# A change to a kernel

A Trainium2 kernel in raw Bass. Each change is traced through the code before it is run; then its result is given, and at the end why.

## The inputs

The reference program's inputs, by name, type and shape:

~~~text
x: float32 [8192, 128]
adj: int32 [8192, 8192]
L1_gnn_W: float32 [128, 128]
L1_gnn_a: float32 [256, 1]
L2_gnn_W: float32 [128, 128]
L2_gnn_a: float32 [256, 1]
L3_gnn_W: float32 [128, 128]
L3_gnn_a: float32 [256]
~~~

## The kernel

This version passes the check below. Parts that the changes do not touch are left out, as marked.

~~~python
from contextlib import ExitStack
import concourse.bass as bass
from concourse import mybir
F32 = mybir.dt.float32
BF16 = mybir.dt.bfloat16
FP8 = mybir.dt.float8e4
I32 = mybir.dt.int32
U32 = mybir.dt.uint32
U8 = mybir.dt.uint8
ALU = mybir.AluOpType
ACT = mybir.ActivationFunctionType
AXX = mybir.AxisListType.X
P = 128
N = 8192
F = 128
T = N // P
HALF = N // 2
SEG = 128
NSEG = N // SEG
SLOTS = 64
GROUPS = 4
PER = SLOTS // GROUPS
CI = 512
NC = N // CI
TC = CI // P
TRB = 8
HT = HALF // P // TRB
BIG = 3.0e38
EPS = 1e-5
THR = 1e-4
QJ = T // 4
WR = 4
def hold(eng, sem, value):
    eng.wait_ge(sem, value)
    if not isinstance(value, int):
        eng.sem_inc(SPARE[0], 1)
SPARE = []
SEMS = []
class Phase:
    def __init__(self, nc):
        self.nc, self.all = nc, []
    def __enter__(self):
        SEMS[:] = [self.take]
        return self
    def take(self, name):
        self.all.append(self.nc.alloc_semaphore(name=name))
        return self.all[-1]
    def __exit__(self, *_):
        self.nc.all_engine_barrier()
        self.nc.clear_and_free_semaphores(self.all)
        self.nc.all_engine_barrier()
class Steps:
    def __init__(self, eng, sem, base=0):
        self.eng, self.sem, self.base, self.n = eng, sem, base, 0
    def did(self, ins):
        self.n += 1
        ins.then_inc(self.sem, 1)
    def settle(self):
        self.eng.wait_ge(self.sem, self.base + self.n)
    def do(self, ins):
        self.did(ins)
        self.settle()
class Tally:
    def __init__(self, eng, sem, start=0):
        self.eng, self.sem, self.n = eng, sem, 0
        self.reg = eng.alloc_register(f"tally_{sem.name}")
        eng.reg_mov(self.reg, start)
    def wait(self, n=1):
        self.eng.reg_add(self.reg, self.reg, n)
        hold(self.eng, self.sem, self.reg)
    def did(self, ins):
        self.n += 1
        ins.then_inc(self.sem, 1)
    def settle(self):
        n, self.n = self.n, 0
        self.wait(n)
    def do(self, ins):
        self.did(ins)
        self.settle()
def neighbour_max(nc, x, adj, mask_t, nm, deg, consts):
    ident_b, iota_b, segbase, = consts
    with ExitStack() as ctx:
        sb = lambda n, s, d: ctx.enter_context(nc.sbuf_tensor(n, s, d))
        sem = SEMS[0]
        adjb = sb("adjb", [P, 2, HALF], I32)
        maskb = sb("maskb", [P, 2, HALF], BF16)
        localb = sb("localb", [P, 2, HALF], BF16)
        stage = sb("stage", [P, T, CI], FP8)
        ring = sb("ring", [P, GROUPS, PER * F], F32)
        top = sb("top", [P, NSEG, 8], F32)
        keys = sb("keys", [P, NSEG * 8], F32)
        srt = sb("srt", [P, SLOTS], F32)
        pad = sb("pad", [P, SLOTS], F32)
        junk = sb("junk", [P, SLOTS], F32)
        idx = sb("idx", [P, 2, SLOTS], U32)
        part = sb("part", [P, GROUPS, F], F32)
        found = sb("found", [P, T], F32)
        degh = sb("degh", [P, T, 2], F32)
        miss = sb("miss", [P, T], F32)
        missed = sb("missed", [P, 1], F32)
        missed_all = sb("missed_all", [P, 1], F32)
        flag = sb("flag", [P, 1], I32)
        tp = [ctx.enter_context(nc.psum_tensor(f"tp{i}", [P, TRB, P], BF16)) for i in range(4)]
        adj_in = [sem("adj_in0"), sem("adj_in1")]
        mask_ready = sem("mask_ready")
        local_made = sem("local_made")
        transposed = sem("transposed")
        evacuated = sem("evacuated")
        stage_out = sem("stage_out")
        dve_step = sem("dve_step")
        idx_ready = sem("idx_ready")
        gathered = [sem(f"gathered{g}") for g in range(GROUPS)]
        ring_used = sem("ring_used")
        missed_ready = sem("missed_ready")
# ... lines 115 to 119 left out
        fb_step = sem("fb_step")
        nm_done = sem("nm_done")
        block = ctx.enter_context(nc.Block())
        x_rows = x
        lim = ring[:, :, :].rearrange("p g n -> p (g n)")
        FJ = 64
        xb = stage[:, :, :].rearrange("p a b -> p (a b)").bitcast(F32)
        tmp = adjb[:, :, :].rearrange("p h n -> p (h n)").bitcast(F32)
        @block.sync
        def _(sp):
            for h in range(2):
                sp.dma_start(adjb[:, h, :], adj[0:P, h * HALF:(h + 1) * HALF]).then_inc(adj_in[h], 16)
            with sp.Fori(1, T) as t:
                for h in range(2):
                    hold(sp, mask_ready, t * 2 - 1 + h)
                    sp.dma_start(adjb[:, h, :], adj[bass.ds(t * P, P), h * HALF:(h + 1) * HALF]).then_inc(adj_in[h], 16)
            sp.wait_ge(flag_ready, 1)
            more = sp.value_load(flag[0:1, 0:1], min_val=0, max_val=1)
            with sp.If(more != 0):
                with sp.Fori(0, T) as t:
                    hold(sp, fb_adj_used, t + 1)
                    sp.dma_start(adjb[:, :, :].rearrange("p h n -> p (h n)"), adj[bass.ds(t * P, P), :]).then_inc(fb_adj, 16)
                    with sp.Fori(0, N // FJ) as s:
                        hold(sp, fb_step, (t * (N // FJ) + s) * 3 + 1)
                        sp.dma_start(
                            xb[:, :].rearrange("p n -> p n"),
                            x_rows[bass.ds(s * FJ, FJ), :].rearrange("j f -> (j f)").partition_broadcast(P),
                        ).then_inc(fb_x, 16)
        @block.gpsimd
        def _(pool):
            with pool.Fori(0, T // 2) as it:
                for k in range(2):
                    hold(pool, idx_ready, it * 2 + k + 1)
                    for g in range(GROUPS):
                        hold(pool, ring_used, (it * 2 + k) * GROUPS + g + 1)
                        for s in range(PER):
                            pool.indirect_dma_start(
                                ring[:, g, s * F:(s + 1) * F], None, x_rows,
                                bass.IndirectOffsetOnAxis(ap=idx[:, k, g * PER + s:g * PER + s + 1], axis=0),
                            ).then_inc(gathered[g], 16)
            pool.wait_ge(missed_ready, 1)
            nc.gpsimd.partition_all_reduce(missed_all[:, :], missed[:, :], P, bass.bass_isa.ReduceOp.max).then_inc(missed_shared, 1)
        @block.scalar
        def _(act):
            act.sem_inc(evacuated, 4)
            act.sem_inc(stage_out, 16)
            with act.Fori(0, T // TC) as it:
                for k in range(TC):
                    t = it * TC + k
                    for h in range(2):
                        hold(act, adj_in[h], (t + 1) * 16)
                        hold(act, local_made, t * 2 + h + 1)
                        hold(act, transposed, t * 8 + (h + 1) * HT)
                        nc.scalar.activation(maskb[:, h, :], adjb[:, h, :], ACT.Sign,
                                             accum_out=degh[:, bass.ds(t, 1), h]).then_inc(mask_ready, 1)
                    if k == 0:
                        hold(act, stage_out, (it + 1) * 16)
                    for b in range(2 * HT):
                        hold(act, transposed, t * 8 + 8 + b + 1)
                        nc.scalar.activation(stage[:, b * TRB:(b + 1) * TRB, k * P:(k + 1) * P],
                                             tp[b % 4][:, :, :], ACT.Copy, saturate=False).then_inc(evacuated, 1)
                hold(act, evacuated, 4 + (it + 1) * 8 * TC)
                act.dma_start(mask_t[bass.ds(it, 1), :, :].rearrange("c p n -> p (c n)"),
                              stage[:, :, :].rearrange("p a b -> p (a b)").bitcast(U8)).then_inc(stage_out, 16)
            act.wait_ge(stage_out, (NC + 1) * 16)
        @block.tensor
        def _(pe):
            pe.sem_inc(transposed, 8)
            with pe.Fori(0, T) as t:
                for h in range(2):
                    pe.wait_ge(mask_ready, t * 2 + h + 1)
                    for b in range(HT):
                        pe.wait_ge(evacuated, t * 8 + h * HT + b + 1)
                        for i in range(TRB):
                            j = (b * TRB + i) * P
                            last = nc.tensor.transpose(tp[(h * HT + b) % 4][:, i, :], maskb[:, h, j:j + P], ident_b[:, :])
                        last.then_inc(transposed, 1)
        @block.vector
        def _(dve):
            dve.sem_inc(local_made, 2)
            dve.sem_inc(ring_used, GROUPS)
            steps = Tally(dve, dve_step)
            def extract(t, k):
                for h in range(2):
                    hold(dve, mask_ready, t * 2 + h + 1)
                    nc.vector.tensor_tensor(
                        out=localb[:, h, :].rearrange("p (s c) -> p s c", c=SEG),
                        in0=maskb[:, h, :].rearrange("p (s c) -> p s c", c=SEG),
                        in1=iota_b[:, :].unsqueeze(1).to_broadcast([P, NSEG // 2, SEG]),
                        op=ALU.mult).then_inc(local_made, 1)
                for h in range(2):
                    hold(dve, local_made, t * 2 + h + 3)
                    for s in range(NSEG // 2):
                        last = nc.vector.max(out=top[:, h * (NSEG // 2) + s, :], in_=localb[:, h, s * SEG:(s + 1) * SEG])
                steps.do(last)
                flat = top[:, :, :].rearrange("p s e -> p (s e)")
                steps.do(nc.vector.scalar_tensor_tensor(out=keys[:, :], in0=flat, scalar=0.0, in1=segbase[:, :], op0=ALU.is_gt, op1=ALU.mult))
                steps.do(nc.vector.tensor_tensor(out=keys[:, :], in0=keys[:, :], in1=flat, op=ALU.add))
                for r in range(SLOTS // 8):
                    steps.do(nc.vector.max(out=srt[:, 8 * r:8 * r + 8], in_=keys[:, :]))
                    steps.do(nc.vector.match_replace(out=keys[:, :], in_to_replace=srt[:, 8 * r:8 * r + 8], in_values=keys[:, :], imm_value=0.0))
                steps.did(nc.vector.tensor_scalar(junk[:, :], srt[:, :], 0.0, 0.0, ALU.is_gt, ALU.add, accum_out=found[:, bass.ds(t, 1)]))
                steps.do(nc.vector.tensor_scalar(pad[:, :], srt[:, :], 0.0, srt[:, 0:1], ALU.is_equal, ALU.mult))
                steps.do(nc.vector.tensor_tensor(out=pad[:, :], in0=pad[:, :], in1=srt[:, :], op=ALU.max))
                steps.did(nc.vector.tensor_scalar(idx[:, k % 2, :], pad[:, :], -1.0, 0.0, ALU.add, ALU.max))
                steps.settle()
                dve.sem_inc(idx_ready, 1)
            def reduce(t):
                for g in range(GROUPS):
                    hold(dve, gathered[g], (t + 1) * 16 * PER)
                    nc.vector.tensor_reduce(part[:, g, :], ring[:, g, :].rearrange("p (k f) -> p f k", f=F), axis=AXX,
                                            op=ALU.max).then_inc(ring_used, 1)
                hold(dve, ring_used, (t + 2) * GROUPS)
                nc.vector.tensor_reduce(nm[:, bass.ds(t, 1), :].rearrange("p o f -> p (o f)"), part[:, :, :].rearrange("p g f -> p f g"), axis=AXX,
                                        op=ALU.max).then_inc(dve_step, 1)
                steps.n += 1
                steps.settle()
            extract(0, 0)
            with dve.Fori(0, T // 2 - 1) as it:
                for k in range(2):
                    extract_at = it * 2 + k + 1
                    extract(extract_at, k + 1)
                    reduce(it * 2 + k)
            extract(T - 1, T - 1)
            reduce(T - 2)
            reduce(T - 1)
            steps.settle()
            dve.wait_ge(mask_ready, 2 * T)
            steps.do(nc.vector.tensor_tensor(out=deg[:, :], in0=degh[:, :, 0], in1=degh[:, :, 1], op=ALU.add))
            steps.do(nc.vector.tensor_tensor(out=miss[:, :], in0=deg[:, :], in1=found[:, :], op=ALU.not_equal))
            nc.vector.tensor_reduce(missed[:, :], miss[:, :], axis=AXX, op=ALU.max).then_inc(missed_ready, 1)
            dve.wait_ge(missed_shared, 1)
            nc.vector.tensor_copy(flag[:, :], missed_all[:, :]).then_inc(flag_ready, 1)
            dve.wait_ge(flag_ready, 1)
            dve.wait_ge(stage_out, (NC + 1) * 16)
            more = dve.value_load(flag[0:1, 0:1], min_val=0, max_val=1)
            with dve.If(more != 0):
# ... lines 257 to 259 left out
                with dve.Fori(0, T) as t:
                    hold(dve, fb_adj, (t + 1) * 16)
                    nc.vector.tensor_scalar(lim, adjb[:, :, :].rearrange("p h n -> p (h n)"), 0.0, 2.0, ALU.not_equal, ALU.mult).then_inc(nm_done, 1)
                    hold(dve, nm_done, t * 3 + 1)
                    nc.vector.tensor_scalar(lim, lim, -1.0, BIG, ALU.add, ALU.mult).then_inc(nm_done, 1)
                    nc.vector.memset(part[:, 0, :], -BIG).then_inc(nm_done, 1)
                    hold(dve, nm_done, t * 3 + 3)
                    with dve.Fori(0, chunks) as s:
# ... lines 268 to 272 left out
                        hold(dve, fb_step, n + 1)
                        nc.vector.tensor_reduce(part[:, 1, :], tmp.rearrange("p (j f) -> p f j", f=F), axis=AXX, op=ALU.max).then_inc(fb_step, 1)
                        hold(dve, fb_step, n + 2)
                        nc.vector.tensor_tensor(out=part[:, 0, :], in0=part[:, 0, :], in1=part[:, 1, :], op=ALU.max).then_inc(fb_step, 1)
                        hold(dve, fb_step, n + 3)
                    nc.vector.tensor_copy(nm[:, bass.ds(t, 1), :].rearrange("p o f -> p (o f)"), part[:, 0, :]).then_inc(fb_adj_used, 1)
                    hold(dve, fb_adj_used, t + 2)
def first_norm(nc, x, X, deg, has, stats):
    with ExitStack() as ctx:
        sem = SEMS[0]
        bn = ctx.enter_context(nc.sbuf_tensor("bn0", [P, T, 6], F32))
        xin = ctx.enter_context(nc.sbuf_tensor("xin", [P, T, F], F32))
        x_in, step, bn_done, ag_done = sem("x_in"), sem("step0"), sem("bn_done"), sem("ag_done")
        block = ctx.enter_context(nc.Block())
        @block.sync
        def _(sp):
            sp.dma_start(xin[:, :, :], x.rearrange("(t p) f -> p t f", p=P)).then_inc(x_in, 16)
        @block.vector
        def _(dve):
            s = Steps(dve, step)
            s.do(nc.vector.tensor_scalar(has[:, :], deg[:, :], 1.0, None, ALU.min))
            s.do(nc.vector.tensor_tensor(out=X[:, :, :], in0=X[:, :, :], in1=has[:, :].unsqueeze(2).to_broadcast([P, T, F]), op=ALU.mult))
            dve.wait_ge(x_in, 16)
            s.do(nc.vector.tensor_tensor(out=X[:, :, :], in0=X[:, :, :], in1=xin[:, :, :], op=ALU.add))
            for t in range(T):
                nc.vector.bn_stats(bn[:, t, :], X[:, t, :]).then_inc(bn_done, 1)
            dve.wait_ge(bn_done, T)
            for t in range(T):
                nc.vector.bn_aggr(stats[:, t, :], bn[:, t, :]).then_inc(ag_done, 1)
            dve.wait_ge(ag_done, T)
# ... lines 303 to 305 left out
    s.do(nc.vector.tensor_tensor(out=X[:, :, :], in0=X[:, :, :], in1=stats[:, :, 0].unsqueeze(2).to_broadcast([P, T, F]), op=ALU.subtract))
    dve.wait_ge(sqrt_done, 1)
    s.do(nc.vector.reciprocal(rstd[:, :], rstd[:, :]))
    s.do(nc.vector.tensor_tensor(out=X[:, :, :], in0=X[:, :, :], in1=rstd[:, :].unsqueeze(2).to_broadcast([P, T, F]), op=ALU.mult))
def attention_layer(nc, layer, W, a_src, a_dst, mask_t, X, has, stats, rstd, ident, lastrow, nhd, dest):
    cut = layer == 1
    with ExitStack() as ctx:
        sb = lambda n, s, d: ctx.enter_context(nc.sbuf_tensor(f"{n}_{layer}", s, d))
        names = [0]
        def sem(n):
            names[0] += 1
            return SEMS[0](f"{n}_{layer}")
        XT = sb("XT", [P, N], F32)
        GX = sb("GX", [P, T, F], F32)
        Wn = sb("Wn", [P, F], F32)
        WT = sb("WT", [P, F], F32)
# ... lines 322 to 327 left out
        D = sb("D", [P, 1], F32)
        nb = sb("nb", [P, 3], F32)
        E = sb("E", [P, T], F32)
        G = sb("G", [P, T], F32)
# ... lines 332 to 336 left out
        banks = [ctx.enter_context(nc.psum_tensor(f"bank{i}_{layer}", [P, 512], F32)) for i in range(8)]
        with ExitStack() as pctx:
            psem = lambda n: SEMS[0](f"{n}_{layer}")
            if cut:
                B = pctx.enter_context(nc.sbuf_tensor("B_1", [P, T], F32))
                rest = pctx.enter_context(nc.sbuf_tensor("rest_1", [P, T], F32))
# ... lines 343 to 349 left out
            NG = T // 4
            @block.sync
            def _(sp):
                sp.dma_start(Wn[:, :], W).then_inc(w_in, 16)
                sp.dma_start(A3[:, 0:1], a_src).then_inc(w_in, 16)
                sp.dma_start(A3[:, 1:2], a_dst).then_inc(w_in, 16)
            @block.gpsimd
            def _(pool):
                pool.wait_ge(dm_sb, 1)
                nc.gpsimd.partition_all_reduce(D[:, :], dm[:, :], P, bass.bass_isa.ReduceOp.max).then_inc(d_all, 1)
            @block.tensor
            def _(pe):
                pe.wait_ge(w_in, 48)
                nc.tensor.transpose(banks[4][:, 0:P], Wn[:, :], ident[:, :]).then_inc(wt_ps, 1)
                pe.wait_ge(wt_sb, 2)
                nc.tensor.matmul(banks[5][:, 0:3], WT[:, :], A3[:, :], start=True, stop=True).then_inc(u_ps, 1)
                if not cut:
                    pe.wait_ge(cm_sb, 1)
                    nc.tensor.matmul(banks[7][:, 0:F], cm[:, :], Wn[:, :], start=True, stop=True).then_inc(wa_ps, 1)
                pe.wait_ge(x_ready, 1)
                for g in range(NG):
                    if g >= 4:
                        pe.wait_ge(ev, g - 3)
                    for k in range(4):
                        last = nc.tensor.transpose(banks[g % 4][:, k * P:(k + 1) * P], X[:, 4 * g + k, :], ident[:, :])
                    last.then_inc(tr, 1)
                pe.wait_ge(u_sb, 2)
                pe.wait_ge(ev, NG)
                for t in range(T):
                    last = nc.tensor.matmul(banks[6][:, 3 * t:3 * t + 3], XT[:, t * P:(t + 1) * P], U3[:, :], start=True, stop=True)
                last.then_inc(sd_ps, 1)
                if not cut:
                    pe.wait_ge(mean_sb, 1)
                    nc.tensor.matmul(banks[4][0:1, 0:F], zc[:, :], Wn[:, :], start=True, stop=True).then_inc(mean_ps, 1)
            @block.scalar
            def _(act):
                act.wait_ge(act_sqrt, 1)
                nc.scalar.activation(rstd[:, :], rstd[:, :], ACT.Sqrt).then_inc(sqrt_done, 1)
                for g in range(NG):
                    act.wait_ge(tr, g + 1)
                    nc.scalar.activation(XT[:, g * CI:(g + 1) * CI], banks[g % 4][:, :], ACT.Copy).then_inc(ev, 1)
                act.wait_ge(nb_sb, 1)
                nc.scalar.activation(E[:, :], sdh[:, :, 1], ACT.Exp, bias=nb[:, 0:1], scale=0.8).then_inc(egb, 1)
                nc.scalar.activation(G[:, :], sdh[:, :, 1], ACT.Exp, bias=nb[:, 1:2], scale=0.2).then_inc(egb, 1)
                if cut:
                    nc.scalar.activation(B[:, :], sdh[:, :, 1], ACT.Exp, bias=nb[:, 2:3]).then_inc(egb, 1)
# ... lines 396 to 443 left out
                    s.do(nc.vector.tensor_scalar(dest["kg"][:, :, 3:6], dest["km"][:, :, 3:6], -1.0, None, ALU.mult))
                    s.do(nc.vector.tensor_copy(dest["km"][:, :, 6], v))
# ... lines 446 to 478 left out
        PO = CI // 2
        made = [0]
        def chunks(eng, chunk, end, say_last=False):
            chunk(0, 0, True)
            with eng.Fori(0, NC // 2 - 1) as it:
                chunk(it * 2 + 1, 1, False)
                chunk(it * 2 + 2, 0, False)
            if say_last:
                chunk(NC - 1, 1, False, True)
            else:
                chunk(NC - 1, 1, False)
            end(NC - 1, 1)
        @block.sync
        def _(sp):
            def load(c, b, k):
                src = mask_t[bass.ds(c, 1), :, :].rearrange("c p (t n) -> p (c t) n", n=CI)
                sp.dma_start(m[:, b, k * QJ:(k + 1) * QJ, :].bitcast(U8), src[:, k * QJ:(k + 1) * QJ, :]).then_inc(mask_in[b][k], 16)
            for b in range(2):
                for k in range(4):
                    load(b, b, k)
            with sp.Fori(0, NC // 2 - 1) as it:
                for b in range(2):
                    for k in range(4):
                        hold(sp, w_made, (it * 2 + b) * T + (k + 1) * QJ)
                        load(it * 2 + b + 2, b, k)
        if not cut:
            @block.gpsimd
            def _(pool):
                def load(c, b):
                    pool.dma_start(nhc[0:1, b, :], nhd[:, bass.ds(c * CI, CI)]).then_inc(nh_in[b], 16)
                for b in range(2):
                    load(b, b)
                with pool.Fori(0, NC // 2 - 1) as it:
                    for b in range(2):
                        hold(pool, post_ps, it * 2 + b + 1)
                        load(it * 2 + b + 2, b)
        @block.tensor
        def _(pe):
            def row_terms(c):
                if cut:
                    pe.wait_ge(rep_used, c + 1)
                nc.tensor.matmul(banks[7][:, :], Urep[:, :], XT[:, bass.ds(c * CI, CI)], start=True, stop=True).then_inc(z_ps, 1)
            def post(c, b):
                if not cut:
                    pe.wait_ge(nh_in[b], (c - b + 2) * 8)
                pe.wait_ge(num_ready, c + 1)
                pe.wait_ge(post_used, c + 1)
                for k in range(TC):
                    out = hb[k // 2]
                    o = (k % 2) * PO
                    lhs = num[:, k * P:(k + 1) * P]
                    if cut:
                        last = nc.tensor.matmul(out[:, o:o + F], lhs, Wn[:, :], start=True, stop=True)
                    else:
                        nc.tensor.matmul(out[:, o:o + F + 1], lhs, Wa[:, :], start=True, stop=False)
                        last = nc.tensor.matmul(out[:, o:o + F + 1], nhc[0:1, b, k * P:(k + 1) * P], mrow[0:1, :], start=False, stop=True)
                last.then_inc(post_ps, 1)
            def chunk(c, b, first, last_chunk=False):
                if first:
                    row_terms(0)
                if cut:
                    for j in range(T):
                        if j == 24 and not first:
                            post(c - 1, 1 - b)
                        g_in_order.wait()
                        nc.tensor.matmul(banks[4][0:8, :], dest["kg"][:, j, :], u[:, j % 4, :], start=(j == 0), stop=False)
                        nc.tensor.matmul(banks[4][0:8, :], dest["km"][:, j, :], m[:, b, j, :], start=False, stop=(j == T - 1)).then_inc(g_used, 1)
                    pe.wait_ge(den_sb, c + 1)
                    pe.wait_ge(z_made, c + 1)
                    for k in range(3):
                        last = nc.tensor.matmul(banks[5 + k][:, :], dest["sel"][0:8, k, :], den7[:, :], start=True, stop=True)
                    last.then_inc(rep_ps, 1)
                for j in range(T):
                    if j == 8 and not first and not cut:
                        post(c - 1, 1 - b)
                    if j == 32 and not last_chunk:
                        row_terms(c + 1)
                    w_in_order.wait()
                    last = nc.tensor.matmul(acc[b][:, :], GX[:, j, :], w[:, j % WR, :], start=(j == 0), stop=(j == T - 1))
                    last.then_inc(w_used, 1)
            w_in_order = Tally(pe, w_made)
            g_in_order = Tally(pe, g_made) if cut else None
            chunks(pe, chunk, post, True)
        @block.scalar
        def _(act):
            def take(c, b):
                hold(act, w_used, WR + (c + 1) * T)
                hold(act, num_used, c + 1)
                if not cut:
                    nc.scalar.activation(num[:, :], acc[b][:, :], ACT.Copy).then_inc(num_ready, 1)
            def expo(c):
                hold(act, mn_done, c + 1)
                nc.scalar.activation(ex[:, :, :], ex[:, :, :], ACT.Exp).then_inc(ex_done, 1)
            def chunk(c, b, first):
                hold(act, q_used, c + 1)
                hold(act, z_ps, c + 1)
                nc.scalar.activation(z[:, b, :], banks[7][:, :], ACT.Relu, bias=D[:, 0:1]).then_inc(z_made, 1)
                hold(act, z_made, c + 1)
                nc.scalar.activation(qb[:, b, :], z[:, b, :], ACT.Exp, scale=-0.8).then_inc(q_ready, 1)
                if cut:
                    if not first:
                        expo(c - 1)
                    hold(act, g_used, 4 + (c + 1) * T)
                    nc.scalar.activation(den7[:, :], banks[4][0:8, :], ACT.Copy).then_inc(den_sb, 1)
                    hold(act, chain, c * 8 + 3)
                    nc.scalar.activation(theta[:, :], den[:, :], ACT.Ln, scale=THR).then_inc(ln_done, 1)
                    hold(act, chain, c * 8 + 8)
                    nc.scalar.activation(theta[:, :], theta[:, :], ACT.Exp).then_inc(th_done, 1)
                elif not first:
                    take(c - 1, 1 - b)
                    expo(c - 1)
            def end(c, b):
                if not cut:
                    take(c, b)
                expo(c)
            chunks(act, chunk, end)
# ... lines 595 to 671 left out
                    def keep(j):
                        nc.vector.scalar_tensor_tensor(out=u[:, j % 4, :], in0=theta[:, :], scalar=E[:, j:j + 1], in1=m[:, b, j, :],
                                                       op0=ALU.is_le, op1=ALU.mult).then_inc(u_made, 1)
# ... lines 675 to 693 left out
            def wait_of(c, b):
                return (c - b + 2) * 8
# ... lines 696 to 699 left out
            chunks(dve, chunk, end)
def program(nc, x, adj, W1, a1, W2, a2, W3, a3, out):
    mask_t = nc.dram_tensor("mask_t", [NC, P, T * CI], U8, kind="Internal").ap()
    nhd = nc.dram_tensor("nhd", [1, N], F32, kind="Internal").ap()
    with ExitStack() as ctx:
        SPARE[:] = [ctx.enter_context(nc.semaphore("spare"))]
        sb = lambda n, s, d: ctx.enter_context(nc.sbuf_tensor(n, s, d))
        X = sb("X", [P, T, F], F32)
        ident = sb("ident", [P, P], F32)
        lastrow = sb("lastrow", [P, P], F32)
        deg = sb("deg", [P, T], F32)
        has = sb("has", [P, T], F32)
        nohas = sb("nohas", [P, T], F32)
        nhT = sb("nhT", [T, P], F32)
        stats = sb("stats", [P, T, 2], F32)
        rstd = sb("rstd", [P, T], F32)
        kg = sb("kg", [P, T, 8], BF16)
        km = sb("km", [P, T, 8], BF16)
        sel = sb("sel", [8, 3, P], F32)
        with Phase(nc), ExitStack() as c0:
            sb0 = lambda n, s, d: c0.enter_context(nc.sbuf_tensor(n, s, d))
            ident_b = sb0("ident_b", [P, P], BF16)
            iota_i = sb0("iota_i", [P, NSEG * 8], I32)
            iota_b = sb0("iota_b", [P, SEG], BF16)
            segbase = sb0("segbase", [P, NSEG * 8], F32)
            with ExitStack() as c1:
                made, used, again = (SEMS[0](n) for n in ("made", "used", "again"))
                block = c1.enter_context(nc.Block())
                @block.gpsimd
                def _(pool):
                    s = Steps(pool, made)
                    s.do(nc.gpsimd.memset(ident[:, :], 0.0))
                    s.do(nc.gpsimd.affine_select(out=ident[:, :], in_=ident[:, :], compare_op=ALU.not_equal, fill=1.0, base=0, pattern=[[-1, P]], channel_multiplier=1))
                    s.do(nc.gpsimd.memset(lastrow[:, :], 0.0))
                    s.do(nc.gpsimd.affine_select(out=lastrow[:, :], in_=lastrow[:, :], compare_op=ALU.not_equal, fill=1.0, base=-(P - 1), pattern=[[0, P]], channel_multiplier=1))
                    s.do(nc.gpsimd.iota(iota_i[:, 0:SEG], pattern=[[1, SEG]], base=1, channel_multiplier=0))
                    pool.wait_ge(used, 2)
                    s.do(nc.gpsimd.iota(iota_i[:, :], pattern=[[SEG, NSEG], [0, 8]], base=0, channel_multiplier=0))
                    s.do(nc.gpsimd.memset(sel[:, :, :], 1.0))
                    for k in range(3):
                        s.do(nc.gpsimd.affine_select(out=sel[:, k, :], in_=sel[:, k, :], compare_op=ALU.is_ge, fill=0.0, base=-3 * k, pattern=[[0, P]], channel_multiplier=1))
                        hi = (2, 5, 6)[k]
                        s.do(nc.gpsimd.affine_select(out=sel[:, k, :], in_=sel[:, k, :], compare_op=ALU.is_ge, fill=0.0, base=hi, pattern=[[0, P]], channel_multiplier=-1))
                @block.vector
                def _(dve):
                    dve.wait_ge(made, 5)
                    nc.vector.tensor_copy(ident_b[:, :], ident[:, :]).then_inc(used, 1)
                    nc.vector.tensor_copy(iota_b[:, :], iota_i[:, 0:SEG]).then_inc(used, 1)
                    dve.wait_ge(made, 6)
                    nc.vector.tensor_copy(segbase[:, :], iota_i[:, :]).then_inc(again, 1)
                    dve.wait_ge(again, 1)
            neighbour_max(nc, x, adj, mask_t, X, deg, (ident_b, iota_b, segbase))
            first_norm(nc, x, X, deg, has, stats)
        with Phase(nc), ExitStack() as c2:
            tps = c2.enter_context(nc.psum_tensor("tps", [T, P], F32))
# ... lines 755 to 757 left out
            def _(dve):
                nc.vector.tensor_scalar(nohas[:, :], has[:, :], -1.0, 1.0, ALU.mult, ALU.add).then_inc(a, 1)
                dve.wait_ge(b, 1)
                nc.vector.tensor_copy(nhT[:, :], tps[:, :]).then_inc(c, 1)
            @block.tensor
            def _(pe):
                pe.wait_ge(a, 1)
                nc.tensor.transpose(tps[:, :], nohas[:, :], ident[:, :]).then_inc(b, 1)
            @block.sync
            def _(sp):
                sp.wait_ge(c, 1)
                sp.dma_start(nhd.rearrange("o (t p) -> (o t) p", p=P), nhT[:, :]).then_inc(d, 16)
                sp.wait_ge(d, 16)
        dest = {"kg": kg, "km": km, "sel": sel}
        with Phase(nc):
            attention_layer(nc, 1, W1, a1[0:F, :], a1[F:2 * F, :], mask_t, X, has, stats, rstd, ident, lastrow, nhd, dest)
        with Phase(nc):
# ... lines 775 to 781 left out
            def _(dve):
                normalise(nc, dve, want, got, Steps(dve, step), X, stats, rstd)
                dve.sem_inc(ready, 1)
            @block.scalar
            def _(act):
                act.wait_ge(want, 1)
                nc.scalar.activation(rstd[:, :], rstd[:, :], ACT.Sqrt).then_inc(got, 1)
            @block.sync
            def _(sp):
                sp.wait_ge(ready, 1)
                sp.dma_start(out.rearrange("(t p) f -> p t f", p=P), X[:, :, :]).then_inc(done, 16)
                sp.wait_ge(done, 16)
_INS = ["x", "adj", "L1_gnn_W", "L1_gnn_a", "L2_gnn_W", "L2_gnn_a", "L3_gnn_W", "L3_gnn_a"]
def kernel(**inputs):
# ... lines 796 to 800 left out
    for name in _INS:
# ... lines 802 to 805 left out
        args.append(nc.dram_tensor(f"in_{name}", a.shape, mybir.dt.from_np(a.dtype), kind="ExternalInput").ap())
    out = nc.dram_tensor("out", (N, F), F32, kind="ExternalOutput").ap()
# ... lines 808 to 811 left out
~~~

## The check

Each version is built for the chip and then run in the instruction-level simulator with its race detector on. The run must end, and the outputs must be finite and agree with the reference within bounds. A version can fail by a data race, a semaphore race, a deadlock, NaN or inf, wrong values, a read of memory that it has not written, or a refusal by the build. The simulator fills memory that was never written with NaN and refuses most reads of bytes that still belong to an earlier tile.

## Change 1, to the kernel above

~~~diff
--- before.py
+++ after.py
@@ -17,7 +17,7 @@
 HALF = N // 2
 SEG = 128
 NSEG = N // SEG
-SLOTS = 64
+SLOTS = 40
 GROUPS = 4
 PER = SLOTS // GROUPS
 CI = 512
@@ -77,36 +77,54 @@
     def do(self, ins):
         self.did(ins)
         self.settle()
-def neighbour_max(nc, x, adj, mask_t, nm, deg, consts):
-    ident_b, iota_b, segbase, = consts
+def neighbour_max(nc, x, adj, mask_t, x_ext, nm, deg, consts):
+    ident_b, iota_b, segbase = consts
     with ExitStack() as ctx:
         sb = lambda n, s, d: ctx.enter_context(nc.sbuf_tensor(n, s, d))
         sem = SEMS[0]
         adjb = sb("adjb", [P, 2, HALF], I32)
         maskb = sb("maskb", [P, 2, HALF], BF16)
-        localb = sb("localb", [P, 2, HALF], BF16)
+        localb = sb("localb", [P, HALF], BF16)
         stage = sb("stage", [P, T, CI], FP8)
         ring = sb("ring", [P, GROUPS, PER * F], F32)
-        top = sb("top", [P, NSEG, 8], F32)
-        keys = sb("keys", [P, NSEG * 8], F32)
+        xs = sb("xs", [P, 3, T, F], BF16)
+        top = sb("top", [P, NSEG, 8], BF16)
+        keys = sb("keys", [P, NSEG, 8], F32)
         srt = sb("srt", [P, SLOTS], F32)
         pad = sb("pad", [P, SLOTS], F32)
-        junk = sb("junk", [P, SLOTS], F32)
+        junk = sb("junk", [P, T], F32)
         idx = sb("idx", [P, 2, SLOTS], U32)
-        part = sb("part", [P, GROUPS, F], F32)
+        part = sb("part", [P, GROUPS + NSEG // 8, F], F32)
+        pen = sb("pen", [P, 2, T], BF16)
+        pen_t = sb("pen_t", [T, 2, P], BF16)
+        several = sb("several", [P, T], F32)
         found = sb("found", [P, T], F32)
-        degh = sb("degh", [P, T, 2], F32)
-        miss = sb("miss", [P, T], F32)
+        due = sb("due", [P, T], F32)
         missed = sb("missed", [P, 1], F32)
         missed_all = sb("missed_all", [P, 1], F32)
         flag = sb("flag", [P, 1], I32)
-        tp = [ctx.enter_context(nc.psum_tensor(f"tp{i}", [P, TRB, P], BF16)) for i in range(4)]
+        ones = sb("ones", [P, 1], BF16)
+        tp = [ctx.enter_context(nc.psum_tensor(f"tp{i}", [P, TRB, P], BF16)) for i in range(2)]
+        cnt = ctx.enter_context(nc.psum_tensor("cnt", [P, 2, T], F32))
+        pen_ps = ctx.enter_context(nc.psum_tensor("pen_ps", [T, P], BF16))
+        sums = [ctx.enter_context(nc.psum_tensor(f"sums{i}", [P, 8, F], F32)) for i in range(2)]
+        x_in = sem("x_in")
+        x_copied = sem("x_copied")
+        split = sem("split")
+        low_ready = sem("low_ready")
+        low_in = sem("low_in")
         adj_in = [sem("adj_in0"), sem("adj_in1")]
         mask_ready = sem("mask_ready")
         local_made = sem("local_made")
         transposed = sem("transposed")
         evacuated = sem("evacuated")
         stage_out = sem("stage_out")
+        counted = sem("counted")
+        pen_ready = sem("pen_ready")
+        pen_turned = sem("pen_turned")
+        pen_in = sem("pen_in")
+        sums_ready = sem("sums_ready")
+        sums_used = sem("sums_used")
         dve_step = sem("dve_step")
         idx_ready = sem("idx_ready")
         gathered = [sem(f"gathered{g}") for g in range(GROUPS)]
@@ -120,13 +138,13 @@
         fb_step = sem("fb_step")
         nm_done = sem("nm_done")
         block = ctx.enter_context(nc.Block())
-        x_rows = x
-        lim = ring[:, :, :].rearrange("p g n -> p (g n)")
+        lim = xs[:, :, :, :].rearrange("p k t f -> p (k t f)").bitcast(F32)[:, 0:N]
         FJ = 64
         xb = stage[:, :, :].rearrange("p a b -> p (a b)").bitcast(F32)
         tmp = adjb[:, :, :].rearrange("p h n -> p (h n)").bitcast(F32)
         @block.sync
         def _(sp):
+            sp.dma_start(nm[:, :, :], x.rearrange("(t p) f -> p t f", p=P)).then_inc(x_in, 16)
             for h in range(2):
                 sp.dma_start(adjb[:, h, :], adj[0:P, h * HALF:(h + 1) * HALF]).then_inc(adj_in[h], 16)
             with sp.Fori(1, T) as t:
@@ -142,11 +160,15 @@
                     with sp.Fori(0, N // FJ) as s:
                         hold(sp, fb_step, (t * (N // FJ) + s) * 3 + 1)
                         sp.dma_start(
-                            xb[:, :].rearrange("p n -> p n"),
-                            x_rows[bass.ds(s * FJ, FJ), :].rearrange("j f -> (j f)").partition_broadcast(P),
+                            xb, x[bass.ds(s * FJ, FJ), :].rearrange("j f -> (j f)").partition_broadcast(P),
                         ).then_inc(fb_x, 16)
         @block.gpsimd
         def _(pool):
+            pool.dma_start(x_ext[0:N, :], x).then_inc(x_copied, 16)
+            pool.wait_ge(low_ready, 1)
+            pool.dma_start(x_ext[N:N + 1, :], part[0:1, 0, :]).then_inc(low_in, 16)
+            pool.wait_ge(x_copied, 16)
+            pool.wait_ge(low_in, 16)
             with pool.Fori(0, T // 2) as it:
                 for k in range(2):
                     hold(pool, idx_ready, it * 2 + k + 1)
@@ -154,100 +176,153 @@
                         hold(pool, ring_used, (it * 2 + k) * GROUPS + g + 1)
                         for s in range(PER):
                             pool.indirect_dma_start(
-                                ring[:, g, s * F:(s + 1) * F], None, x_rows,
+                                ring[:, g, s * F:(s + 1) * F], None, x_ext,
                                 bass.IndirectOffsetOnAxis(ap=idx[:, k, g * PER + s:g * PER + s + 1], axis=0),
                             ).then_inc(gathered[g], 16)
             pool.wait_ge(missed_ready, 1)
             nc.gpsimd.partition_all_reduce(missed_all[:, :], missed[:, :], P, bass.bass_isa.ReduceOp.max).then_inc(missed_shared, 1)
         @block.scalar
         def _(act):
-            act.sem_inc(evacuated, 4)
+            act.sem_inc(evacuated, 2)
             act.sem_inc(stage_out, 16)
-            with act.Fori(0, T // TC) as it:
+            def turn_in(t, k):
+                hold(act, pen_turned, t + 1)
+                nc.scalar.activation(pen_t[:, k % 2, :], pen_ps[:, :], ACT.Copy).then_inc(pen_in, 1)
+            def stages(it, first):
                 for k in range(TC):
                     t = it * TC + k
                     for h in range(2):
                         hold(act, adj_in[h], (t + 1) * 16)
                         hold(act, local_made, t * 2 + h + 1)
                         hold(act, transposed, t * 8 + (h + 1) * HT)
-                        nc.scalar.activation(maskb[:, h, :], adjb[:, h, :], ACT.Sign,
-                                             accum_out=degh[:, bass.ds(t, 1), h]).then_inc(mask_ready, 1)
+                        nc.scalar.activation(maskb[:, h, :], adjb[:, h, :], ACT.Sign).then_inc(mask_ready, 1)
                     if k == 0:
                         hold(act, stage_out, (it + 1) * 16)
                     for b in range(2 * HT):
                         hold(act, transposed, t * 8 + 8 + b + 1)
                         nc.scalar.activation(stage[:, b * TRB:(b + 1) * TRB, k * P:(k + 1) * P],
-                                             tp[b % 4][:, :, :], ACT.Copy, saturate=False).then_inc(evacuated, 1)
-                hold(act, evacuated, 4 + (it + 1) * 8 * TC)
+                                             tp[b % 2][:, :, :], ACT.Copy, saturate=False).then_inc(evacuated, 1)
+                    if k or not first:
+                        turn_in(t - 1, k - 1)
+                hold(act, evacuated, 2 + (it + 1) * 8 * TC)
                 act.dma_start(mask_t[bass.ds(it, 1), :, :].rearrange("c p n -> p (c n)"),
                               stage[:, :, :].rearrange("p a b -> p (a b)").bitcast(U8)).then_inc(stage_out, 16)
+            stages(0, True)
+            with act.Fori(1, T // TC) as it:
+                stages(it, False)
+            turn_in(T - 1, T - 1)
             act.wait_ge(stage_out, (NC + 1) * 16)
         @block.tensor
         def _(pe):
             pe.sem_inc(transposed, 8)
-            with pe.Fori(0, T) as t:
-                for h in range(2):
-                    pe.wait_ge(mask_ready, t * 2 + h + 1)
-                    for b in range(HT):
-                        pe.wait_ge(evacuated, t * 8 + h * HT + b + 1)
-                        for i in range(TRB):
-                            j = (b * TRB + i) * P
-                            last = nc.tensor.transpose(tp[(h * HT + b) % 4][:, i, :], maskb[:, h, j:j + P], ident_b[:, :])
-                        last.then_inc(transposed, 1)
+            pe.wait_ge(split, 5)
+            def sum_groups(t, k):
+                hold(pe, pen_ready, t + 1)
+                nc.tensor.transpose(pen_ps[:, :], pen[:, k % 2, :], ident_b[:, :]).then_inc(pen_turned, 1)
+                pe.wait_ge(pen_in, t + 1)
+                for e in range(NSEG // 8):
+                    pe.wait_ge(sums_used, t * (NSEG // 8) + e + 1)
+                    for half in range(2):
+                        g0 = 8 * e + 4 * half
+                        nc.tensor.matmul(sums[e % 2][:, 4 * half:4 * half + 4, :].rearrange("p g f -> p (g f)"), pen_t[:, k % 2, :],
+                                         ident_b[0:T, g0:g0 + 4].unsqueeze(2).to_broadcast([T, 4, F]), start=True, stop=False, skip_group_check=True)
+                        for g in range(4):
+                            for part_ in range(3):
+                                last = nc.tensor.matmul(sums[e % 2][:, 4 * half + g, :], stage[:, g0 + g, k * P:(k + 1) * P], xs[:, part_, g0 + g, :],
+                                                        start=False, stop=(part_ == 2), skip_group_check=True)
+                    last.then_inc(sums_ready, 1)
+            def tiles(it, first):
+                for k in range(TC):
+                    t = it * TC + k
+                    for h in range(2):
+                        pe.wait_ge(mask_ready, t * 2 + h + 1)
+                        for b in range(HT):
+                            pe.wait_ge(evacuated, t * 8 + h * HT + b + 1)
+                            for i in range(TRB):
+                                j = (b * TRB + i) * P
+                                last = nc.tensor.transpose(tp[(h * HT + b) % 2][:, i, :], maskb[:, h, j:j + P], ident_b[:, :])
+                            last.then_inc(transposed, 1)
+                    hold(pe, evacuated, t * 8 + 8 + 2)
+                    for g in range(T):
+                        last = nc.tensor.matmul(cnt[:, k % 2, g:g + 1], stage[:, g, k * P:(k + 1) * P], ones[:, :], start=True, stop=True)
+                    last.then_inc(counted, 1)
+                    if k or not first:
+                        sum_groups(t - 1, (k - 1) % TC)
+            tiles(0, True)
+            with pe.Fori(1, T // TC) as it:
+                tiles(it, False)
+            sum_groups(T - 1, TC - 1)
         @block.vector
         def _(dve):
             dve.sem_inc(local_made, 2)
             dve.sem_inc(ring_used, GROUPS)
+            dve.sem_inc(sums_used, 2)
             steps = Tally(dve, dve_step)
+            nc.vector.memset(part[0:1, 0, :], -BIG).then_inc(low_ready, 1)
+            steps.did(nc.vector.memset(ones[:, :], 1.0))
+            dve.wait_ge(x_in, 16)
+            for k in range(3):
+                nc.vector.tensor_copy(xs[:, k, :, :], nm[:, :, :]).then_inc(split, 1)
+                dve.wait_ge(split, 2 * k + 1)
+                if k < 2:
+                    nc.vector.tensor_tensor(out=nm[:, :, :], in0=nm[:, :, :], in1=xs[:, k, :, :], op=ALU.subtract).then_inc(split, 1)
+                    dve.wait_ge(split, 2 * k + 2)
+            dve.wait_ge(low_in, 16)
             def extract(t, k):
                 for h in range(2):
                     hold(dve, mask_ready, t * 2 + h + 1)
                     nc.vector.tensor_tensor(
-                        out=localb[:, h, :].rearrange("p (s c) -> p s c", c=SEG),
+                        out=localb[:, :].rearrange("p (s c) -> p s c", c=SEG),
                         in0=maskb[:, h, :].rearrange("p (s c) -> p s c", c=SEG),
                         in1=iota_b[:, :].unsqueeze(1).to_broadcast([P, NSEG // 2, SEG]),
                         op=ALU.mult).then_inc(local_made, 1)
-                for h in range(2):
                     hold(dve, local_made, t * 2 + h + 3)
                     for s in range(NSEG // 2):
-                        last = nc.vector.max(out=top[:, h * (NSEG // 2) + s, :], in_=localb[:, h, s * SEG:(s + 1) * SEG])
-                steps.do(last)
-                flat = top[:, :, :].rearrange("p s e -> p (s e)")
-                steps.do(nc.vector.scalar_tensor_tensor(out=keys[:, :], in0=flat, scalar=0.0, in1=segbase[:, :], op0=ALU.is_gt, op1=ALU.mult))
-                steps.do(nc.vector.tensor_tensor(out=keys[:, :], in0=keys[:, :], in1=flat, op=ALU.add))
+                        last = nc.vector.max(out=top[:, h * (NSEG // 2) + s, :], in_=localb[:, s * SEG:(s + 1) * SEG])
+                    steps.do(last)
+                hold(dve, counted, t + 1)
+                c = cnt[:, k % 2, :]
+                nc.vector.tensor_scalar(pen[:, k % 2, :], c, 1.0, -BIG, ALU.not_equal, ALU.mult).then_inc(pen_ready, 1)
+                steps.did(nc.vector.tensor_scalar(several[:, :], c, 2.0, None, ALU.is_ge))
+                steps.did(nc.vector.tensor_reduce(deg[:, bass.ds(t, 1)], c, axis=AXX, op=ALU.add))
+                steps.settle()
+                steps.did(nc.vector.tensor_tensor(out=junk[:, :], in0=several[:, :], in1=c, op=ALU.mult))
+                steps.do(nc.vector.scalar_tensor_tensor(out=keys[:, :, :], in0=top[:, :, :], scalar=0.0, in1=segbase[:, :, :], op0=ALU.is_gt, op1=ALU.mult))
+                steps.did(nc.vector.tensor_reduce(due[:, bass.ds(t, 1)], junk[:, :], axis=AXX, op=ALU.add))
+                steps.do(nc.vector.tensor_tensor(out=keys[:, :, :], in0=keys[:, :, :], in1=top[:, :, :], op=ALU.add))
+                steps.do(nc.vector.tensor_tensor(out=keys[:, :, :], in0=keys[:, :, :], in1=several[:, :].unsqueeze(2).to_broadcast([P, NSEG, 8]), op=ALU.mult))
                 for r in range(SLOTS // 8):
-                    steps.do(nc.vector.max(out=srt[:, 8 * r:8 * r + 8], in_=keys[:, :]))
-                    steps.do(nc.vector.match_replace(out=keys[:, :], in_to_replace=srt[:, 8 * r:8 * r + 8], in_values=keys[:, :], imm_value=0.0))
-                steps.did(nc.vector.tensor_scalar(junk[:, :], srt[:, :], 0.0, 0.0, ALU.is_gt, ALU.add, accum_out=found[:, bass.ds(t, 1)]))
-                steps.do(nc.vector.tensor_scalar(pad[:, :], srt[:, :], 0.0, srt[:, 0:1], ALU.is_equal, ALU.mult))
-                steps.do(nc.vector.tensor_tensor(out=pad[:, :], in0=pad[:, :], in1=srt[:, :], op=ALU.max))
-                steps.did(nc.vector.tensor_scalar(idx[:, k % 2, :], pad[:, :], -1.0, 0.0, ALU.add, ALU.max))
-                steps.settle()
+                    steps.do(nc.vector.max(out=srt[:, 8 * r:8 * r + 8], in_=keys[:, :, :]))
+                    if r + 1 < SLOTS // 8:
+                        steps.do(nc.vector.match_replace(out=keys[:, :, :], in_to_replace=srt[:, 8 * r:8 * r + 8], in_values=keys[:, :, :], imm_value=0.0))
+                steps.do(nc.vector.tensor_scalar(pad[:, :], srt[:, :], 0.0, float(N + 1), ALU.is_equal, ALU.mult))
+                steps.do(nc.vector.scalar_tensor_tensor(out=idx[:, k % 2, :], in0=srt[:, :], scalar=-1.0, in1=pad[:, :], op0=ALU.add, op1=ALU.add))
                 dve.sem_inc(idx_ready, 1)
-            def reduce(t):
+                steps.do(nc.vector.tensor_scalar(pad[:, :], srt[:, :], 0.0, None, ALU.is_gt))
+                steps.did(nc.vector.tensor_reduce(found[:, bass.ds(t, 1)], pad[:, :], axis=AXX, op=ALU.add))
+            def finish(t):
+                for e in range(NSEG // 8):
+                    hold(dve, sums_ready, t * (NSEG // 8) + e + 1)
+                    nc.vector.tensor_reduce(part[:, GROUPS + e, :], sums[e % 2][:, :, :].rearrange("p g f -> p f g"), axis=AXX,
+                                            op=ALU.max).then_inc(sums_used, 1)
                 for g in range(GROUPS):
                     hold(dve, gathered[g], (t + 1) * 16 * PER)
                     nc.vector.tensor_reduce(part[:, g, :], ring[:, g, :].rearrange("p (k f) -> p f k", f=F), axis=AXX,
                                             op=ALU.max).then_inc(ring_used, 1)
                 hold(dve, ring_used, (t + 2) * GROUPS)
-                nc.vector.tensor_reduce(nm[:, bass.ds(t, 1), :].rearrange("p o f -> p (o f)"), part[:, :, :].rearrange("p g f -> p f g"), axis=AXX,
-                                        op=ALU.max).then_inc(dve_step, 1)
-                steps.n += 1
-                steps.settle()
+                hold(dve, sums_used, (t + 1) * (NSEG // 8) + 2)
+                steps.do(nc.vector.tensor_reduce(nm[:, bass.ds(t, 1), :].rearrange("p o f -> p (o f)"), part[:, :, :].rearrange("p g f -> p f g"),
+                                                 axis=AXX, op=ALU.max))
             extract(0, 0)
             with dve.Fori(0, T // 2 - 1) as it:
                 for k in range(2):
-                    extract_at = it * 2 + k + 1
-                    extract(extract_at, k + 1)
-                    reduce(it * 2 + k)
+                    extract(it * 2 + k + 1, k + 1)
+                    finish(it * 2 + k)
             extract(T - 1, T - 1)
-            reduce(T - 2)
-            reduce(T - 1)
-            steps.settle()
-            dve.wait_ge(mask_ready, 2 * T)
-            steps.do(nc.vector.tensor_tensor(out=deg[:, :], in0=degh[:, :, 0], in1=degh[:, :, 1], op=ALU.add))
-            steps.do(nc.vector.tensor_tensor(out=miss[:, :], in0=deg[:, :], in1=found[:, :], op=ALU.not_equal))
-            nc.vector.tensor_reduce(missed[:, :], miss[:, :], axis=AXX, op=ALU.max).then_inc(missed_ready, 1)
+            finish(T - 2)
+            finish(T - 1)
+            steps.do(nc.vector.tensor_tensor(out=due[:, :], in0=due[:, :], in1=found[:, :], op=ALU.not_equal))
+            nc.vector.tensor_reduce(missed[:, :], due[:, :], axis=AXX, op=ALU.max).then_inc(missed_ready, 1)
             dve.wait_ge(missed_shared, 1)
             nc.vector.tensor_copy(flag[:, :], missed_all[:, :]).then_inc(flag_ready, 1)
             dve.wait_ge(flag_ready, 1)
@@ -282,7 +357,7 @@
         sem = SEMS[0]
         bn = ctx.enter_context(nc.sbuf_tensor("bn0", [P, T, 6], F32))
         xin = ctx.enter_context(nc.sbuf_tensor("xin", [P, T, F], F32))
-        x_in, step, bn_done, ag_done = sem("x_in"), sem("step0"), sem("bn_done"), sem("ag_done")
+        x_in, step, bn_done, ag_done = sem("x_again"), sem("step0"), sem("bn_done"), sem("ag_done")
         block = ctx.enter_context(nc.Block())
         @block.sync
         def _(sp):
@@ -700,6 +775,7 @@
             chunks(dve, chunk, end)
 def program(nc, x, adj, W1, a1, W2, a2, W3, a3, out):
     mask_t = nc.dram_tensor("mask_t", [NC, P, T * CI], U8, kind="Internal").ap()
+    x_ext = nc.dram_tensor("x_ext", [N + 1, F], F32, kind="Internal").ap()
     nhd = nc.dram_tensor("nhd", [1, N], F32, kind="Internal").ap()
     with ExitStack() as ctx:
         SPARE[:] = [ctx.enter_context(nc.semaphore("spare"))]
@@ -713,16 +789,14 @@
         nhT = sb("nhT", [T, P], F32)
         stats = sb("stats", [P, T, 2], F32)
         rstd = sb("rstd", [P, T], F32)
-        kg = sb("kg", [P, T, 8], BF16)
-        km = sb("km", [P, T, 8], BF16)
         sel = sb("sel", [8, 3, P], F32)
         with Phase(nc), ExitStack() as c0:
             sb0 = lambda n, s, d: c0.enter_context(nc.sbuf_tensor(n, s, d))
             ident_b = sb0("ident_b", [P, P], BF16)
-            iota_i = sb0("iota_i", [P, NSEG * 8], I32)
             iota_b = sb0("iota_b", [P, SEG], BF16)
-            segbase = sb0("segbase", [P, NSEG * 8], F32)
+            segbase = sb0("segbase", [P, NSEG, 8], F32)
             with ExitStack() as c1:
+                iota_i = c1.enter_context(nc.sbuf_tensor("iota_i", [P, NSEG * 8], I32))
                 made, used, again = (SEMS[0](n) for n in ("made", "used", "again"))
                 block = c1.enter_context(nc.Block())
                 @block.gpsimd
@@ -746,9 +820,9 @@
                     nc.vector.tensor_copy(ident_b[:, :], ident[:, :]).then_inc(used, 1)
                     nc.vector.tensor_copy(iota_b[:, :], iota_i[:, 0:SEG]).then_inc(used, 1)
                     dve.wait_ge(made, 6)
-                    nc.vector.tensor_copy(segbase[:, :], iota_i[:, :]).then_inc(again, 1)
+                    nc.vector.tensor_copy(segbase[:, :, :].rearrange("p s e -> p (s e)"), iota_i[:, :]).then_inc(again, 1)
                     dve.wait_ge(again, 1)
-            neighbour_max(nc, x, adj, mask_t, X, deg, (ident_b, iota_b, segbase))
+            neighbour_max(nc, x, adj, mask_t, x_ext, X, deg, (ident_b, iota_b, segbase))
             first_norm(nc, x, X, deg, has, stats)
         with Phase(nc), ExitStack() as c2:
             tps = c2.enter_context(nc.psum_tensor("tps", [T, P], F32))
@@ -768,6 +842,8 @@
                 sp.wait_ge(c, 1)
                 sp.dma_start(nhd.rearrange("o (t p) -> (o t) p", p=P), nhT[:, :]).then_inc(d, 16)
                 sp.wait_ge(d, 16)
+        kg = sb("kg", [P, T, 8], BF16)
+        km = sb("km", [P, T, 8], BF16)
         dest = {"kg": kg, "km": km, "sel": sel}
         with Phase(nc):
             attention_layer(nc, 1, W1, a1[0:F, :], a1[F:2 * F, :], mask_t, X, has, stats, rstd, ident, lastrow, nhd, dest)
~~~

### Trace

1. The diff in order.
- SLOTS goes 64 to 40, so PER is 10.
- `neighbour_max` gains `x_ext`. `localb` is halved; `xs`, `pen`, `pen_t`, `several`, `due` and `ones` are added; `top` becomes BF16; `degh` and `miss` go.
- PSUM: `tp` goes from 4 to 2; `cnt`, `pen_ps` and two `sums` are added. New semaphores include `split`, `low_in`, `counted`, `pen_ready`, `pen_turned`, `pen_in`, `sums_ready` and `sums_used`.
- SP loads x into `nm`. Pool builds `x_ext` and gathers from it.
- ACT gains `turn_in` and a peeled first trip. PE gains counting matmuls and `sum_groups`.
- DVE gains the split of x, a new `extract`, and `finish` in place of `reduce`.
- `program`: `kg` and `km` move later, `iota_i` narrows to c1, `segbase` becomes 3-D.

2. SBUF space. Outer tensors: X 32768, ident and lastrow 1024, deg/has/nohas 768, nhT 512, stats 512, rstd 256, sel 1536, ident_b and iota_b 512, segbase 2048: 39936 bytes. Inner: adjb 32768, maskb 16384, localb 8192, stage 32768, ring 20480, xs 49152, top 1024, keys 2048, srt and pad 320, junk 256, idx 320, part 6144, pen 256, pen_t 512, several/found/due 768, four tiny ones about 128 padded: 171520. The total is 211456, under the about 208 KiB that the Trainium skill's SBUF page gives as usable. It fits narrowly.

3. PSUM. Two `tp` of 2048 bytes, `cnt` 512, `pen_ps` 256, two `sums` of 4096. With whole-bank placement that is 2+1+1+4 = 8 banks, and each 512-column matmul stays in one bank. Placement is the builder's and is not printed.

4. Arithmetic. `stage[:, g, k*P:(k+1)*P]` has j on partitions and i on columns, so its product with `ones` gives the count per segment. Three BF16 parts hold a 24-bit fp32 value. `pen` is -BIG unless the count is 1; BIG fits BF16, and adding x does not overflow. The start=True matmul covers all 512 columns of a bank before the start=False ones add to it. Padding indices are 0 - 1 + 8193 = 8192 = N, the row filled from `part`. Values hold.

5. Start-up. `split` goes 1, 2, 3, 4, 5, each waited on by DVE, and PE waits for 5. `ones` is written earlier on the same strictly FIFO DVE queue, so split 5 covers it. `part[0:1, 0, :]` is read by the Pool DMA, and DVE waits `low_in` 16 before `finish` overwrites it. Pool waits both `x_copied` and `low_in` before gathering. Closed.

6. `tp` with two buffers: `evacuated` starts at 2; PE waits t*8+h*4+b+1. For t=0, b=2 it needs 3, one real evacuation, freeing `tp[0]`. ACT's end-of-chunk wait 2+(it+1)*32 matches.

7. `pen` slots: `extract(2, ·)` rewrites slot 0 after `finish(0)`, whose `sums_ready` waits follow PE's transpose of pen(0). `pen_ps` is rewritten after `pen_in` t. `pen_t` slot parity follows t; at k=0, `turn_in(t - 1, -1)` uses slot 1 and PE uses (3)%2 = 1. Agreed.

8. Can cnt(t+1) meet DVE's reads of cnt(t) in the shared bank? In the steady state `sum_groups(t-1)` lies between them, and its e=2 wait needs the first reduce of `finish(t-1)`, which comes after `extract(t)`. At t=0 no `sum_groups` intervenes: cnt(1) waits only `evacuated` 18, which depends on `local_made` 4 but not on pen(0). The bytes differ (slots 0 and 1), while the bank and quadrants are the same, and nothing printed orders them. In time, cnt(1) follows the signs and eight evacuations of about 1 µs each, whereas DVE needs 32 short maxes and a few small ops, so actual overlap looks unlikely. This remains a possible bank conflict.

9. Does the `Tally` bookkeeping survive the loop? `did` raises the Python count `n`; `settle` emits `reg_add(self.reg, self.reg, n)` and a wait, then sets n to 0. The body of `Fori` is emitted once, so n at the end of the body must equal n at its entry.
- Before the loop: the `ones` memset leaves n=1. In `extract(0, 0)` the first `steps.do(last)` makes 2 and adds 2: correct.
- Inside `extract`: the `several` and `deg` pair is settled; `junk` settles with the next do, as does `due`; the later dos settle singly.
- The last line is `steps.did(nc.vector.tensor_reduce(found[...]...))`, with no settle. `extract(0, 0)` therefore leaves n=1. The old `extract` ended with `steps.settle()`, n=0.

10. The body by hand. Entry n=1. At k=0, `extract` begins with `steps.do(last)` at h=0: n becomes 2, and the emitted code is "register += 2, wait". It leaves n=1 from `found`. `finish(it*2)` ends with `steps.do(...)`: n=2, add 2, n=0. At k=1, `extract` starts from 0, so its first do adds 1; it leaves 1, and `finish` adds 2 and leaves 0. The body ends with n=0 although it was emitted with entry n=1.

11. At run time, it=0: the pending `found` increment from `extract(0, 0)` supplies the additional one, so the register equals the semaphore throughout. At it=1 nothing is pending: the last `finish` settled everything. The first do of `extract(3, 1)` adds 2 to the register while only one increment, from the last of the 32 maxes, is issued. Writing S for the value at the end of it=0, DVE waits for `dve_step` >= S+2 and the semaphore reaches S+1.

12. Could another increment fill the gap? In the printed lines `dve_step` is raised only through `steps` on DVE, and DVE is the engine waiting. The partly omitted lines 257 to 259 lie after the loop in DVE's stream and cannot be reached. So DVE stops in `extract(3, 1)` at h=0. `finish(2)` never runs, `sums_used` stops, PE stops in `sum_groups(2)` and the others follow. The loop has T//2-1 = 31 trips, so trip 1 always occurs.

13. Remaining places. `iota_i` is freed after its reader finishes (`again`). `kg` and `km` are allocated before their first use in `dest`. `pad` is rewritten after the `idx` op has been settled.

14. Weighing. The hang in step 11 is certain on every schedule, at the start of the second loop trip. The bank contact in step 8 occurs earlier but is only possible, on different bytes and with a time gap. The forecast is a deadlock: the unsettled `found` step leaves the loop body adding one count too many per trip.

Verdict before the run: it deadlocks (chance of passing: 3 in 100).

### Result

The version failed with a data race.

~~~text
PsumBankConflict: PSUM bank conflict (core 0): PE WRITE(cnt) and the earlier DVE READ(cnt) both use PSUM bank 2, partitions 0-31, and nothing orders them: the earlier instruction is DVE instruction #80 and engine PE is only synchronized with DVE instructions through #44.
Prior Instruction I-4040 : DVE TensorTensor out=[dt.float32@junk_set:[[64, 128], [1, 64]]] in=[dt.float32@several_set:[[64, 128], [1, 64]], dt.float32@cnt_set:[[128, 128], [1, 64]]] op=AluOpType.mult  update:S[dve_step]++1
Current Instruction I-1140 :  PE Matmult wait:S[evacuated]>=18 out=[dt.float32@cnt_set+64:[[128, 128], [1, 1]]] in=[dt.bfloat16@ones_set:[[1, 128], [1, 1]], dt.float8e4@stage_set+128:[[32768, 128], [1, 128]]] start_tensor_calc=True stop_tensor_calc=True tile_size=(128, 128) tile_position=(0, 0) 
~~~

## Trying a fix

Step 8 found this: PE's `evacuated` >= 18 matmul writes cnt(1) in bank 2 beside DVE #80, the `junk` read of cnt(0); PE is synchronized only through #44. A repair must order PE after that last read. Steps 9 to 11 give the deadlock behind it, mended too.

~~~diff
--- before.py
+++ after.py
@@ -243,4 +243,6 @@
                                 last = nc.tensor.transpose(tp[(h * HT + b) % 2][:, i, :], maskb[:, h, j:j + P], ident_b[:, :])
                             last.then_inc(transposed, 1)
+                    if k or not first:
+                        hold(pe, pen_ready, t)
                     hold(pe, evacuated, t * 8 + 8 + 2)
                     for g in range(T):
@@ -283,5 +285,4 @@
                 hold(dve, counted, t + 1)
                 c = cnt[:, k % 2, :]
-                nc.vector.tensor_scalar(pen[:, k % 2, :], c, 1.0, -BIG, ALU.not_equal, ALU.mult).then_inc(pen_ready, 1)
                 steps.did(nc.vector.tensor_scalar(several[:, :], c, 2.0, None, ALU.is_ge))
                 steps.did(nc.vector.tensor_reduce(deg[:, bass.ds(t, 1)], c, axis=AXX, op=ALU.add))
@@ -289,4 +290,5 @@
                 steps.did(nc.vector.tensor_tensor(out=junk[:, :], in0=several[:, :], in1=c, op=ALU.mult))
                 steps.do(nc.vector.scalar_tensor_tensor(out=keys[:, :, :], in0=top[:, :, :], scalar=0.0, in1=segbase[:, :, :], op0=ALU.is_gt, op1=ALU.mult))
+                nc.vector.tensor_scalar(pen[:, k % 2, :], c, 1.0, -BIG, ALU.not_equal, ALU.mult).then_inc(pen_ready, 1)
                 steps.did(nc.vector.tensor_reduce(due[:, bass.ds(t, 1)], junk[:, :], axis=AXX, op=ALU.add))
                 steps.do(nc.vector.tensor_tensor(out=keys[:, :, :], in0=keys[:, :, :], in1=top[:, :, :], op=ALU.add))
@@ -300,5 +302,5 @@
                 dve.sem_inc(idx_ready, 1)
                 steps.do(nc.vector.tensor_scalar(pad[:, :], srt[:, :], 0.0, None, ALU.is_gt))
-                steps.did(nc.vector.tensor_reduce(found[:, bass.ds(t, 1)], pad[:, :], axis=AXX, op=ALU.add))
+                steps.do(nc.vector.tensor_reduce(found[:, bass.ds(t, 1)], pad[:, :], axis=AXX, op=ALU.add))
             def finish(t):
                 for e in range(NSEG // 8):
~~~

`pen` becomes the last reader of `cnt`, after the `junk` step is settled, and PE waits for `pen_ready` t before writing cnt(t). That count needs only counted(t-1) and finish(t-3), both served by earlier PE work, so no cycle forms. With `found` settled, the loop body enters and leaves with n=0. The remaining risk is a later fault in the left-out fallback, in values or in a phase not yet reached. Chance of passing: 77 in 100.

The patched version passed the check.

The run confirms the patches together; no hunk was tested alone, and the patched version was not run on a chip. The fault is cured. PE gives up counting tile 1 before `pen` of tile 0 is made, and `pen` waits for the `junk` and `keys` steps. The forecast's "both served by earlier PE work" is false for finish(t-3), which also waits for Pool's `gathered`. Those gathers need only `idx_ready` and `ring_used` from earlier DVE work, so still no cycle forms.

## Why change 1 failed

The deciding rule comes from the message and from the Trainium skill's PSUM page: two engines must be ordered per bank and quadrant, not per byte, so two slots of one tensor in one bank give no protection. Before the change DVE read no PSUM in these lines; tile counts came from ACT's `accum_out`, and `evacuated` ordered ACT and PE on `tp`.

The second fault's rule is that a `Tally` count must be the same at entry and exit of a `Fori` body, because the body is emitted once. The old `extract` kept it by ending in `steps.settle()`.

On a chip nothing arbitrates such a contact: the PSUM page gives status 1004 and mostly wrong data for the colliding reader. Whether the two overlap in time is not run.

The trace in hindsight. Step 8 reached the exact pair and the right wait, then discounted it because "actual overlap looks unlikely". Step 14 ranked it as "only possible". The check's race detector asks for an order, not for an overlap, and step 8 itself had found that "nothing printed orders them". The conflict at tile 1 is therefore met before the second loop trip.

The count in steps 9 to 12 stands by the code. That hang was never shown by a run, since the first message came before it and the patched version already has `steps.do` on `found`.

Step 5 was right about `ones`: PE's wait on `split` 5, a later increment from the DVE queue, covers the earlier memset. The patched version leaves that memset as it was and passes.

To carry over. When a PSUM tile is double-buffered inside one bank, check each engine pair by bank and quadrant, including the peeled first trip where an ordering step is skipped. An unordered pair there is a failure of this check, however far apart in time it seems.
